# A change to a kernel

A Trainium2 kernel in raw Bass. Each change is traced through the code before it is run; then its result is given, and at the end why.

## The inputs

From the reference program:

~~~python
kernel_name = 'mk_decoder_postln_d4_seqx_r8_b21d94'
~~~

The reference program's inputs, by name, type and shape:

~~~text
x: float32 [8, 128, 512]
ctx_4096: float32 [8, 128, 512]
mask_BxSxS2_ff0: float32 [8, 128, 128]
L0_attn_wq: float32 [512, 512]
L0_attn_bq: float32 [512]
L0_attn_wk: float32 [512, 512]
L0_attn_bk: float32 [512]
L0_attn_wv: float32 [512, 512]
L0_attn_bv: float32 [512]
L0_attn_wl: float32 [512, 512]
L0_attn_bl: float32 [512]
L0_xattn_Wq: float32 [4096, 512]
L0_xattn_Wk: float32 [1024, 512]
L0_xattn_Wv: float32 [1024, 512]
L0_xattn_Wd: float32 [512, 4096]
L0_ffn_Wq: float32 [64, 512]
L0_ffn_Wr: float32 [48, 64]
L0_ffn_aux_keys: float32 [128, 64]
L0_ffn_aux_values: float32 [128, 512]
L0_ffn_Wvd: float32 [32, 512]
L0_ffn_Wvu: float32 [512, 32]
L0_ffn_Wu1: float32 [128, 512]
L0_ffn_bu1: float32 [128]
L0_ffn_Wu2: float32 [1, 128]
L0_ffn_bu2: float32 [1]
L0_ffn_gate_w1: float32 []
L0_ffn_gate_bias: float32 []
L0_ffn_log_rel: float32 [128]
L1_attn_Wq: float32 [512, 512]
L1_attn_Wk: float32 [512, 128]
L1_attn_Wv: float32 [512, 128]
L1_attn_Wo: float32 [512, 512]
L1_xattn_wq: float32 [512, 4096]
L1_xattn_wk: float32 [512, 1024]
L1_xattn_wv: float32 [512, 1024]
L1_xattn_wo: float32 [4096, 512]
L1_ffn_W_base: float32 [512, 512]
L1_ffn_b_base: float32 [512]
L1_ffn_W_gate: float32 [8, 512]
L1_ffn_W_thr: float32 [1, 512]
L1_ffn_b_thr: float32 [1]
L1_ffn_A: float32 [8, 16, 512]
L1_ffn_B: float32 [8, 512, 16]
L2_attn_Wq: float32 [512, 512]
L2_attn_bq: float32 [512]
L2_attn_Wk: float32 [512, 512]
L2_attn_bk: float32 [512]
L2_attn_Wv: float32 [512, 512]
L2_attn_bv: float32 [512]
L2_attn_Wo: float32 [512, 512]
L2_attn_bo: float32 [512]
L2_ffn_W_base: float32 [512, 512]
L2_ffn_b_base: float32 [512]
L2_ffn_W_router: float32 [8, 512]
L2_ffn_A: float32 [8, 16, 512]
L2_ffn_B: float32 [8, 512, 16]
L3_attn_Wqkv: float32 [512, 384]
L3_attn_bqkv: float32 [384]
L3_attn_Wo: float32 [128, 512]
L3_attn_bo: float32 [512]
L3_xattn_Wq: float32 [1536, 512]
L3_xattn_Wk: float32 [384, 512]
L3_xattn_Wv: float32 [384, 512]
L3_xattn_Wo: float32 [512, 1536]
L3_ffn_W_base: float32 [512, 512]
L3_ffn_b_base: float32 [512]
L3_ffn_W_router: float32 [8, 512]
L3_ffn_A: float32 [8, 16, 512]
L3_ffn_B: float32 [8, 512, 16]
~~~

## The kernel

This version passes the check below. Parts that the changes do not touch are left out, as marked.

~~~python
from contextlib import ExitStack
import numpy as np
import concourse.bass as bass
from concourse import mybir
F32 = mybir.dt.float32
BF16 = mybir.dt.bfloat16
ALU = mybir.AluOpType
ACT = mybir.ActivationFunctionType
AX = mybir.AxisListType
P = 128
B = 8
D = 512
KC = D // P
T = B * P
HALF = T // 2
NEG = -1e30
EPS = 1e-5
class Signal:
    def __init__(self, nc, stack, name, step=1):
        self.sem, self.step = stack.enter_context(nc.semaphore(name)), step
        self.count = self.base = 0
    def __call__(self, n):
        return self.sem, self.base + self.step * n
    def one(self):
        self.count += self.step
        return self.sem, self.step
    def all(self):
        return self.sem, self.count
    def close(self):
        self.base = self.count
def spread(t, n, at=1):
    if at == 1:
        return t.rearrange("p (o m) -> p o m", o=1).broadcast_to((t.shape[0], n, t.shape[1]))
    return t.rearrange("p (m o) -> p m o", o=1).broadcast_to((t.shape[0], t.shape[1], n))
def four(t):
    return t.rearrange("p (a n) -> p a n", a=4)
def rows_of(b):
    return slice(b * P, (b + 1) * P)
def build(nc, dram, out):
    with ExitStack() as stack:
        PE, AC, DV, PO, SP = nc.tensor, nc.scalar, nc.vector, nc.gpsimd, nc.sync
        engines = (PE, AC, DV, PO)
        signals = []
        def signal(name, step=1):
            signals.append(Signal(nc, stack, name, step))
            return signals[-1]
        def sbuf(name, shape, scope=stack, kind=F32):
            return scope.enter_context(nc.sbuf_tensor(name, shape, kind))
# ... lines 49 to 51 left out
        arenas = [sbuf(f"weights{n}", [P, 9240]) for n in range(2)]
        banks = stack.enter_context(nc.psum_tensor("banks", [P, 8, 512], F32))
        psum = [banks[:, n, :] for n in range(8)]
        const = sbuf("const", [P, dram["const"].shape[1]])
        ident = const[:, 0:P]
# ... lines 57 to 69 left out
        dve_step, pool_step = signal("dve_step"), signal("pool_step")
        moments, rstd, normed, x_turned, xT_here = (Signal(nc, stack, n) for n in ("moments", "rstd", "normed", "x_turned", "xT_here"))
        def then(instruction):
            instruction.then_inc(*dve_step.one())
            DV.wait_ge(*dve_step.all())
        class Arena:
            def __init__(self, stage):
                self.memory, self.here, self.at = arenas[stage % 2], weights_in[stage % 2], 0
            def place(self, rows, cols):
                view = self.memory[0:rows, self.at:self.at + cols]
                self.at += cols
                assert self.at <= self.memory.shape[1]
                return view
# ... lines 83 to 92 left out
        def low_consts():
            PO.wait_ge(*const_in.all())
            PO.tensor_copy(low_ident[:, :], ident)
            PO.tensor_copy(low_causal[:, :, :], spread(causal, 2)).then_inc(*low_here.one())
        stats = sbuf("norm_stats", [P, B, 6])
        mean_var = sbuf("norm_mv", [P, B, 2])
        spreads, inverse = sbuf("norm_spread", [P, B]), sbuf("norm_rs", [P, B])
        class Norm:
# ... lines 101 to 107 left out
            def normed(self, b):
                return normed.sem, self.first + b + 1
            def here(self, b):
                return xT_here.sem, self.first_turned + b + 1
            def stats(self, b, added):
                DV.wait_ge(*added)
                then(DV.bn_stats(stats[:, b, :], x[:, b, :]))
                DV.bn_aggr(mean_var[:, b, :], stats[:, b, :]).then_inc(*moments.one())
            def root(self, b):
                PO.wait_ge(moments.sem, self.first + b + 1)
                PO.tensor_tensor(spreads[:, b:b + 1], mean_var[:, b, 1:2], eps_row[:, 0:1], ALU.add).then_inc(*pool_step.one())
                PO.wait_ge(*pool_step.all())
                PO.tensor_tensor(inverse[:, b:b + 1], spreads[:, b:b + 1], minus_half_row[:, 0:1], ALU.pow).then_inc(*rstd.one())
            def scale(self, b):
                DV.wait_ge(rstd.sem, self.first + b + 1)
                DV.tensor_scalar(x[:, b, :], x[:, b, :], mean_var[:, b, 0:1], inverse[:, b:b + 1], ALU.subtract, ALU.mult).then_inc(*normed.one())
            def turn(self, b):
                PE.wait_ge(*self.normed(b))
                if b >= self.depth:
                    PE.wait_ge(*self.here(b - self.depth))
                for k in range(KC):
                    mm = PE.transpose(psum[self.banks[b]][:, rows_of(k)], x[:, b, rows_of(k)], ident)
                mm.then_inc(*x_turned.one())
            def copy(self, b):
                AC.wait_ge(x_turned.sem, self.first_turned + b + 1)
                AC.activation(xT[:, :, rows_of(b)], four(psum[self.banks[b]][:, :]), ACT.Copy).then_inc(*xT_here.one())
# ... lines 134 to 138 left out
        HEADS, HD, QUARTERS, QT_ = 32, 16, 4, T // 4
# ... lines 140 to 149 left out
        def load_heads(stage):
            a = Arena(stage)
            v = {}
            for c, n in enumerate("qkv"):
                v[n] = a.place(P, KC * D).rearrange("p (k n) -> p k n", k=KC)
                SP.dma_start(v[n], dram[f"L0_attn_w{n}"]).then_inc(*h_w_in[c].one())
                SP.dma_start(xT[:, :, c * QT_:(c + 1) * QT_], dram["xT"][:, :, c * QT_:(c + 1) * QT_]).then_inc(*xT_in[c].one())
                if c == 0:
                    v["bias"] = a.place(P, 12).rearrange("p (k n) -> p k n", k=3)
                    SP.dma_start(v["bias"], dram["L0_attn_b"]).then_inc(*h_bias_in.one())
            SP.dma_start(xT[:, :, 3 * QT_:], dram["xT"][:, :, 3 * QT_:]).then_inc(*xT_in[3].one())
            SP.dma_start(const[:, :], dram["const"]).then_inc(*const_in.one())
# ... lines 162 to 165 left out
        def between_heads(stage, load_next, v):
            norm = Norm((2, 3))
            with ExitStack() as scope:
                q16 = x[:, 4:8, :].rearrange("p b (h t) -> p (b h) t", t=64)
                K = sbuf("k_blocks", [P, 4, HEADS, PITCH], scope)
                V = sbuf("v_blocks", [P, 4, V1, PITCH], scope)
                E = [sbuf(f"E{n}_s0", [P, 16, 32], scope) for n in range(4)]
                PT = [sbuf(f"PT{n}_s0", [P, 16, 32], scope) for n in range(4)]
# ... lines 174 to 186 left out
                def sp_heads():
# ... lines 188 to 198 left out
                    def load_v(q):
# ... lines 200 to 202 left out
                        for j in range(4):
                            SP.dma_start(V[in32(j), j, 0:HD, 0:64], v_view[q, j]).then_inc(*h_v_in.one())
# ... lines 205 to 211 left out
                    for q in range(2):
                        load_qk(q + 1)
                        if q == 0:
                            SP.dma_start(x[:, 0:4, :], dram["x"][:, 0:4, :]).then_inc(*rows_in.one())
# ... lines 216 to 222 left out
                    SP.dma_start(v["late_rows"], dram["x"][:, 4:8, :]).then_inc(*late_rows_in.one())
                    following = load_next()
                    return following
                def pe_heads():
                    def jobs(q, ms):
                        for m in ms:
# ... lines 229 to 231 left out
                            if q == 0 and m % 2 == 0:
                                PE.wait_ge(*h_w_in[m // 2].all())
                            if m == 0:
                                PE.wait_ge(*xT_in[q].all())
# ... lines 236 to 259 left out
                    def turn_back(q):
                        PE.wait_ge(*const_in.all())
                        PE.wait_ge(*h_o(4 * q + 4))
                        for d in range(HD):
                            to = psum[(4 if q == 3 else 0) + d // 8]
# ... lines 265 to 288 left out
                def act_heads():
                    for q in range(QUARTERS):
                        for n in range(4):
                            AC.wait_ge(*h_centred(4 * q + n + 1))
                            AC.activation(E[n][:, :, :], E[n][:, :, :], ACT.Exp).then_inc(*h_exp.one())
                    for b in range(B):
                        norm.copy(b)
                def dve_heads():
                    def drains(q, ms):
                        for m in ms:
                            n = 6 * q + m
                            to, source = v["staged"][m], psum[4 + n % 4].rearrange("p (o n) -> p o n", o=2)
# ... lines 301 to 307 left out
                            else:
                                for o in range(2):
                                    ins = DV.tensor_scalar(to[:, o, :].rearrange("p (j r i) -> p r j i", j=4, r=4), source[:, o, :].rearrange("p (r j i) -> p r j i", r=4, j=4),
                                                           v["bias"][:, 2, 2 * (m % 2) + o:2 * (m % 2) + o + 1], None, ALU.add)
                            ins.then_inc(*h_drained.one())
                    def centre(q):
                        for n in range(4):
# ... lines 315 to 319 left out
                            DV.tensor_tensor(E[n][:, :, :], tiles, spread(small[n][:, 0, :], 32, at=2), ALU.subtract).then_inc(*h_centred.one())
                    def turn(q):
                        for n in range(4):
                            DV.wait_ge(*h_exp(4 * q + n + 1))
                            if q:
                                DV.wait_ge(*h_mix(4 * (q - 1) + n + 1))
                            DV.transpose(PT[n][:, :, :].rearrange("p i n -> p (i n)"), E[n][:, :, :].rearrange("p i n -> p (i n)")).then_inc(*h_pt.one())
# ... lines 327 to 336 left out
                    def add(q):
                        DV.wait_ge(*(rows_in if q < 2 else late_rows_in).all())
                        DV.wait_ge(*h_back(q + 1))
                        if q == 2:
                            DV.wait_ge(*h_score(16))
                        for half in range(2):
                            b = 2 * q + half
                            rows = x[:, b, :] if q < 2 else v["late_rows"][:, b - 4, :]
                            DV.tensor_tensor(x[:, b, :].rearrange("p (h d) -> p h d", d=HD), turned_back(q, half),
                                             rows.rearrange("p (h d) -> p h d", d=HD), ALU.add).then_inc(*h_sum.one())
                    def normalise(bs):
                        for b in bs:
                            norm.stats(b, h_sum(b + 1))
                        for b in bs:
                            norm.scale(b)
# ... lines 352 to 357 left out
                    for q in range(3):
                        centre(q)
                        drains(q + 1, range(4, 5))
                        turn(q)
# ... lines 362 to 371 left out
                    turn(3)
# ... lines 373 to 377 left out
                def pool_heads():
                    PO.memset(V[:, :, :, :], 0.0).then_inc(*pool_step.one())
                    PO.wait_ge(*pool_step.all())
                    for j in range(4):
                        ins = PO.memset(V[in32(j), j, HD, :], 1.0)
                    ins.then_inc(*pool_step.one())
                    PO.wait_ge(*pool_step.all())
                    PO.memset(K[:, 2:4, :, :], 0.0).then_inc(*h_clear.one())
                    for b in range(B):
                        norm.root(b)
                following = sp_heads()
                pe_heads()
                act_heads()
                dve_heads()
# ... lines 392 to 398 stand in the diff
        x_prob, x_pturn, x_pt = (signal(f"cross_{n}") for n in ("probs", "probs_turned", "pt_here"))
        x_mix, x_ot, x_out, x_sum = (signal(f"cross_{n}") for n in ("mixed", "ot_here", "out_product", "x_added"))
        def load_cross_qkv(layer, views, g):
            for name in ("wq", "wk", "wv"):
                SP.dma_start(views[name][g % 2], dram[f"{layer}_x{name}"][g]).then_inc(*xwqkv_in[g % 2].one())
        def load_cross(stage, free):
            layer = {1: "L0", 4: "L1"}[stage]
            if free:
                SP.wait_ge(*free)
# ... lines 408 to 426 stand in the diff
                V = [sbuf(f"V{n}_{stage}", [P, B, P], scope) for n in range(2)]
                turned = [sbuf(f"turned{n}_{stage}", [P, 4, P], scope) for n in range(2)]
                S = [sbuf(f"S{n}_x{stage}", [P, 4, P], scope) for n in range(3)]
# ... lines 430 to 436 stand in the diff
                def jobs_at(step, part):
                    g, b = divmod(step, B)
                    if g + 1 >= G8:
                        return []
                    plan = plans[g]
                    first = NJ - sum(plan[b:])
                    mine = [(g + 1, i) for i in range(first, first + plan[b])]
                    return mine[:1] if part == 0 else mine[1:]
# ... lines 445 to 450 left out
                    at = jobs.index(i)
                    return (g, jobs[at - 2]) if at >= 2 else (g - 1, i + NJ - 2)
                def head_of(i):
                    return 0 if i < 4 else (i - 4) // 2
                def half_of(i):
# ... lines 456 to 469 stand in the diff
                        if i == 0:
                            PE.wait_ge(xwqkv_in[g % 2].sem, qkv_base[g % 2] + 48 * (g // 2 + 1))
                        last = behind(g, i)
                        if last[0] >= 0:
                            if is_value(last[1]):
# ... lines 475 to 477 left out
                        if is_value(i):
                            half = i - 4
                            for b in range(4 * half, 4 * half + 4):
                                for k in range(KC):
                                    mm = PE.matmul(bank[:, rows_of(b % 4)], ctxT[:, k, rows_of(b)], views["wv"][g % 2][:, k, :], start=k == 0, stop=k == KC - 1)
                            mm.then_inc(*xv_mm.one())
                        else:
                            source = ctxT if i < 2 else xT
                            if g == 0 and i in (2, 3):
                                PE.wait_ge(*before.here(4 * (i - 2) + 3))
                            for k in range(KC):
# ... lines 489 to 494 stand in the diff
                        job(0, i)
                    before.turn(B - 1)
                    for i in order[2:]:
                        job(0, i)
                    for i in range(2):
                        job(1, i)
                    for step in range(units + 3):
                        if step < units:
# ... lines 503 to 507 left out
                                PE.wait_ge(*x_masked(u - 1))
                            for h in range(4):
                                mm = PE.matmul(psum[2 + u % 2][:, rows_of(h)], QT[g % 2][:, h, rows_of(b)], KT[g % 2][:, rows_of(b)], start=True, stop=True)
                            mm.then_inc(*x_score.one())
                        for j in jobs_at(step, 0):
                            job(*j)
# ... lines 514 to 534 stand in the diff
                            PE.wait_ge(*x_pt(u + 1))
                            if b == 0:
# ... lines 537 to 547 stand in the diff
                        if g >= 2:
                            AC.wait_ge(*x_mix(B * (g - 1)))
                        AC.wait_ge(*xv_mm(2 * g + half + 1))
                        AC.activation(V[g % 2][:, 4 * half:4 * half + 4, :], four(psum[i % 2][:, :]), ACT.Copy).then_inc(*xv_here.one())
                    AC.wait_ge(*before.added)
                    for i in range(NJ):
                        if is_value(i):
                            value_copy(0, i)
                    for step in range(units + 3):
                        if step < units:
                            u = step
                            s, e, sm = S[u % 3], E[u % 3], small[u % 3]
# ... lines 560 to 562 left out
                            for j in range(4):
                                ins = AC.activation(e[:, j, :], s[:, j, :], ACT.Exp, bias=sm[:, 0, j:j + 1], scale=1.0, accum_out=sm[:, 1, j:j + 1])
                            ins.then_inc(*x_exp.one())
                        for j in jobs_at(step, 0):
                            if is_value(j[1]):
                                value_copy(*j)
                        if 2 <= step < units + 2:
                            u = step - 2
# ... lines 571 to 586 stand in the diff
                    def rope(g, i):
                        j, bank, dst = roped_index(g, i), psum[i % 2], roped_to(g, i)
                        t = turned[j % 2]
                        if i == 0 and g >= 2:
                            DV.wait_ge(*x_score(B * (g - 1)))
                        DV.wait_ge(*x_proj(j + 1))
                        if j >= 2:
                            DV.wait_ge(*x_roped(j - 1))
# ... lines 595 to 600 stand in the diff
                    for i in range(NJ):
                        if not is_value(i):
                            rope(0, i)
                    for i in range(2):
                        rope(1, i)
                    for step in range(units + 3):
                        if step < units:
                            u = step
                            s, e, sm = S[u % 3], E[u % 3], small[u % 3]
                            DV.wait_ge(*x_score(u + 1))
                            if u >= 3:
                                DV.wait_ge(*x_exp(u - 2))
                            mask = spread(causal, 4) if stage == 1 else spread(views["mask"][:, u % B, :], 4)
# ... lines 614 to 648 stand in the diff
                act_cross()
                dve_cross()
                pool_cross()
            return close(norm, x_sum.all())
        SLOTS, BOT, RD, VB = 128, 64, 48, 32
# ... lines 654 to 657 left out
        def load_slots(stage, free):
# ... lines 659 to 662 left out
            return v, a.here.all()
        def slots(stage, before, v, here):
            norm = Norm((2, 3))
            TANH = float(np.sqrt(2.0 / np.pi))
            with ExitStack() as scope:
                G = sbuf("G", [P, KC, 2 * SLOTS], scope)
                values = sbuf("slot_values", [SLOTS, D], scope)
# ... lines 670 to 673 left out
                hid, poly = (sbuf(f"slot_{n}", [P, 2, HALF], scope) for n in ("hidden", "poly"))
                sc, at, rep, E, ET = (sbuf(f"slot_{n}", [P, B, SLOTS], scope) for n in ("scores", "attn", "rest", "E", "ET"))
# ... lines 676 to 678 left out
                def half_of(n):
                    return slice(n * HALF, (n + 1) * HALF)
                def four_batches(n):
                    return slice(4 * n, 4 * n + 4)
                def scores_of(b, which):
                    return psum[b // 2].rearrange("p (c s n) -> p c s n", c=2, s=2)[:, :, which, :]
                def pe_slots():
# ... lines 686 to 689 left out
                    def scores(b):
                        for k in range(KC):
                            mm = PE.matmul(psum[b // 2][:, b % 2 * 256:(b % 2 + 1) * 256], xT[:, k, rows_of(b)], G[:, k, :], start=k == 0, stop=k == KC - 1)
                        mm.then_inc(*g_scores.one())
                    def mix(n):
                        PE.wait_ge(*g_exp(n + 1))
                        for b in range(4 * n, 4 * n + 4):
                            mm = PE.transpose(psum[6 + n][:, rows_of(b % 4)], E[:, b, :], ident)
# ... lines 698 to 703 left out
                    PE.wait_ge(*before.added)
# ... lines 705 to 709 left out
                    for k in range(KC):
                        mm = PE.matmul(psum[3][:, rows_of(k)], v["Wq"][:, rows_of(k)], v["aux_keysT"], start=True, stop=True)
# ... lines 712 to 714 left out
                    before.turn(B - 1)
# ... lines 716 to 718 left out
                    for k in range(KC):
                        mm = PE.matmul(psum[2][:, rows_of(k)], v["Wq"][:, rows_of(k)], H[:, :], start=True, stop=True)
# ... lines 721 to 746 left out
                def act_slots():
# ... lines 748 to 750 left out
                    def tanh(n):
                        AC.wait_ge(*g_gate_dve(n + 1))
                        AC.activation(poly[:, n, :], poly[:, n, :], ACT.Tanh, scale=TANH).then_inc(*g_gate_act.one())
# ... lines 754 to 758 left out
                    def turned(n):
                        AC.wait_ge(*g_turn(n + 1))
                        AC.activation(ET[:, four_batches(n), :], four(psum[6 + n]), ACT.Copy).then_inc(*g_et.one())
                    AC.wait_ge(*before.added)
# ... lines 763 to 766 left out
                    AC.activation(G[:, :, SLOTS:], four(psum[3]), ACT.Copy).then_inc(*g_prep_act.one())
                    hidden(0)
                    AC.wait_ge(*g_prep_mm(6))
                    AC.activation(values[:, :], psum[7][:, :], ACT.Copy).then_inc(*g_prep_act.one())
# ... lines 771 to 775 left out
                    AC.activation(gate[:, :], gate[:, :], ACT.Tanh, scale=0.5).then_inc(*g_gate_act.one())
                    turned(0)
                    AC.wait_ge(*g_gate_dve(6))
                    AC.activation(gate[:, :], gate[:, :], ACT.Tanh, scale=0.5).then_inc(*g_gate_act.one())
# ... lines 780 to 783 left out
                def pool_slots():
                    PO.wait_ge(*before.added)
                    PO.memset(ones_sq[:, :], 1.0).then_inc(*g_double.one())
                    for b in range(B):
                        PO.wait_ge(*before.here(b))
                        PO.tensor_tensor(x[:, b, :], x[:, b, :], x[:, b, :], ALU.add).then_inc(*g_double.one())
                    for b in range(B):
                        norm.root(b)
                def dve_slots():
# ... lines 793 to 819 left out
                    def add(n):
                        for b in range(4 * n, 4 * n + 4):
                            if b >= 2:
                                norm.scale(b - 2)
                            DV.wait_ge(*g_mix(b + 1))
                            DV.wait_ge(*g_double(b + 2))
                            DV.scalar_tensor_tensor(x[:, b, :], psum[4 + b % 2][:, :], coef[:, b:b + 1], x[:, b, :], ALU.mult, ALU.add).then_inc(*g_sum.one())
                            norm.stats(b, g_sum(b + 1))
                    DV.wait_ge(*before.added)
# ... lines 829 to 837 left out
                    DV.tensor_copy(G[:, :, 0:SLOTS], four(psum[2])).then_inc(*g_prep_dve.one())
# ... lines 839 to 882 left out
        def load_experts(stage, free):
            SP.wait_ge(*free)
            a = Arena(stage)
            layer = {5: "L1", 8: "L2", 11: "L3"}[stage]
# ... lines 887 to 895 left out
        def experts(stage, before, parts, here):
            norm = Norm((1,) if stage != 11 else ())
            pairs = B // 2
            with ExitStack() as scope:
# ... lines 900 to 908 left out
                def pe_experts():
# ... lines 910 to 925 left out
                    PE.wait_ge(*before.added)
# ... lines 927 to 947 left out
                def act_experts():
                    AC.wait_ge(*before.added)
                    for i in range(pairs):
# ... lines 951 to 961 left out
                        AC.activation(hwT[:, :, :], psum[0][:, 0:2 * P].rearrange("p (c n) -> p c n", c=2), ACT.Copy).then_inc(*e_copied.one())
# ... lines 963 to 965 left out
                def pool_experts():
                    PO.wait_ge(*before.added)
                    PO.wait_ge(*here)
                    for b in range(B):
                        PO.wait_ge(*before.here(b))
                        PO.tensor_tensor(x[:, b, :], x[:, b, :], parts["bias"], ALU.add).then_inc(*e_biased.one())
                    for b in range(B):
                        norm.root(b)
                def dve_experts():
                    def softmax_input(i):
# ... lines 976 to 991 left out
                        DV.tensor_tensor(logits[:, :, :], logits[:, :, :], every(top), ALU.subtract).then_inc(*e_exp_in.one())
# ... lines 993 to 1017 left out
                    def add(i):
                        for b in (2 * i, 2 * i + 1):
                            DV.wait_ge(*e_biased(b + 1))
                            DV.wait_ge(*e_raised(b + 1))
                            DV.tensor_tensor(x[:, b, :], base_bank(b)[:, :], x[:, b, :], ALU.add).then_inc(*e_sum.one())
                        for b in (2 * i, 2 * i + 1):
                            norm.stats(b, e_sum(b + 1))
                    def scale(i):
                        for b in (2 * i, 2 * i + 1):
                            norm.scale(b)
# ... lines 1028 to 1054 left out
        def feature_attention(stage, before, ctx, here):
            norm = Norm((3,))
            scale = float(P) ** -0.5
            units = B * KC
            with ExitStack() as scope:
                E = [sbuf(f"E_feature{n}", [P, D], scope) for n in range(4)]
                PT = [sbuf(f"PT_feature{c}", [P, KC, D], scope) for c in range(2)]
# ... lines 1062 to 1150 left out
        def single_head(stage, before, v, here):
            norm = Norm((0, 1))
            scale = float(P) ** -0.5
            with ExitStack() as scope:
                QK = sbuf("QK9", [P, 2, T], scope)
                V = sbuf("V9", [P, B, P], scope)
                E = [sbuf(f"E{n}_9", [P, 4, P], scope) for n in range(2)]
                small = [sbuf(f"sm{n}_9", [P, 4, 4], scope) for n in range(2)]
                PT = [sbuf(f"PT{n}_9", [P, 4, P], scope) for n in range(2)]
                OT = [sbuf(f"OT{n}_9", [P, 4, P], scope) for n in range(2)]
# ... lines 1161 to 1254 left out
                    def add(b):
                        DV.wait_ge(*o_biased(b + 1))
                        DV.wait_ge(*o_out(b + 1))
                        DV.tensor_tensor(x[:, b, :], psum[4 + b % 2][:, :], x[:, b, :], ALU.add).then_inc(*o_sum.one())
                        norm.stats(b, o_sum(b + 1))
# ... lines 1260 to 1293 left out
        def load_latent(stage, free):
            SP.wait_ge(*free)
            a = Arena(stage)
            views = {"wk": a.place(P, KC * 4 * H96).rearrange("p (k n) -> p k n", k=KC)}
# ... lines 1298 to 1304 left out
        def latent(stage, before, views, here):
            norm = Norm((2, 3))
            scale = float(H96) ** -0.5
            units, halves = B * G4, 2 * G4
            with ExitStack() as scope:
                QT = [sbuf(f"QT{c}_10", [H96, 4, HALF], scope) for c in range(2)]
                KT = sbuf("KT10", [H96, G4, B, 2, P], scope)
                V = [sbuf(f"V{c}_10", [P, 2, 4, H96], scope) for c in range(2)]
                E = [sbuf(f"E{n}_10", [P, 4, 2 * P], scope) for n in range(3)]
                small = [sbuf(f"sm{n}_10", [P, 4, 4], scope) for n in range(3)]
                PT = sbuf("PT10", [P, 2, 4, P], scope)
                OT = [sbuf(f"OT{n}_10", [P, 3, P], scope) for n in range(2)]
# ... lines 1317 to 1321 left out
                first = len(jobs)
# ... lines 1323 to 1333 left out
                def jobs_at(step, part):
                    q, i = divmod(step, 4)
                    if q + 1 >= halves:
                        return []
                    start = first if q == 0 else first + 11 + 5 * (q - 1)
                    plan = (3, 3, 3, 2) if q == 0 else (2, 1, 1, 1)
                    mine = list(range(start + sum(plan[:i]), start + sum(plan[:i + 1])))
                    return mine[:1] if part == 0 else mine[1:]
# ... lines 1342 to 1353 left out
                def pe_latent():
                    def job(n):
                        kind, q, at, _ = jobs[n]
# ... lines 1357 to 1359 left out
                        if kind == "k":
                            tile, s = at
                            source = xT if s else ctxT
# ... lines 1363 to 1371 left out
                        else:
                            source = xT if at else ctxT
# ... lines 1374 to 1463 left out
                def act_latent():
# ... lines 1465 to 1470 left out
                    for step in range(units + 3):
                        if step < units:
# ... lines 1473 to 1477 left out
                            for j in range(4):
                                source = psum[j // 2][:, j % 2 * 256:(j % 2 + 1) * 256]
# ... lines 1480 to 1538 left out
                wqv_base, wo_base = [s.count - 32 for s in l_wqv_in], [s.count - 16 for s in l_wo_in]
# ... lines 1540 to 1545 left out
        HEADS, HD = 32, 16
# ... lines 1547 to 1564 left out
        def small_attention(stage, before, v, here):
# ... lines 1566 to 1569 left out
            with ExitStack() as scope:
# ... lines 1571 to 1573 left out
                V = [sbuf(f"V{c}_{stage}", [P, kv, 32], scope) for c in range(2)]
                OT = [sbuf(f"OT{c}_{stage}", [P, 4, P], scope) for c in range(2)]
# ... lines 1576 to 1579 left out
                E = [sbuf(f"E{n}_s{stage}", [P, 8, P], scope) for n in range(2)]
                top = [sbuf(f"top{n}_s{stage}", [P, 8], scope) for n in range(2)]
                PT = [sbuf(f"PT{n}_s{stage}", [P, 8, P], scope) for n in range(2)]
# ... lines 1583 to 1609 left out
                def pe_small():
# ... lines 1611 to 1624 left out
                    def product(b, kind):
                        free(b, kind)
                        if kind == "q":
                            PE.wait_ge(*before.here(b))
                            for t in range(4):
                                for k in range(KC):
                                    mm = PE.matmul(work[:, rows_of(t)], v["Wq"][:, k, rows_of(t)], xT[:, k, rows_of(b)], start=k == 0, stop=k == KC - 1)
                            mm.then_inc(*s_q.one())
                        elif kind == "k":
                            for t in range(kt):
                                for k in range(KC):
                                    mm = PE.matmul(work[:, rows_of(t)], v["Wk"][:, k, rows_of(t)], xT[:, k, rows_of(b)], start=k == 0, stop=k == KC - 1)
                            if rotary:
                                for k in range(KC):
                                    mm = PE.matmul(work[:, P:2 * P], xT[:, k, rows_of(b)], v["Wv"][:, k, :], start=k == 0, stop=k == KC - 1)
                            mm.then_inc(*s_k.one())
                        elif kind == "v":
                            for k in range(KC):
                                mm = PE.matmul(work, xT[:, k, rows_of(b)], v["Wv"][:, k, :], start=k == 0, stop=k == KC - 1)
                            mm.then_inc(*s_v.one())
                        elif kind == "turn_q":
                            PE.wait_ge(*s_raw(b + 1))
                            PE.wait_ge(*s_qcos(b + 1))
                            PE.matmul(work, turn16, raw[:, :, :], start=True, stop=True).then_inc(*s_rq.one())
                        elif kind == "turn_k":
                            PE.wait_ge(*s_kraw(b + 1))
                            PE.wait_ge(*s_v_here(b + 1))
                            PE.wait_ge(*s_kcos(b + 1))
                            PE.matmul(work[:, 0:P], turn16, kraw[:, :], start=True, stop=True).then_inc(*s_rk.one())
                        elif kind == "out":
                            if b + 2 < B:
                                PE.wait_ge(*(s_qsin if rotary else s_roped)(b + 3))
                            else:
                                PE.wait_ge(*(s_ksin if rotary else s_v_here)(B))
                                PE.wait_ge(*(norm.here(b - 1) if rotary else s_sum(b)))
                            PE.wait_ge(*s_divided(4 * b + 4))
                            for k in range(KC):
                                mm = PE.matmul(work, OT[b % 2][:, k, :], v["Wo"][:, k, :], start=k == 0, stop=k == KC - 1)
                            mm.then_inc(*s_out.one())
# ... lines 1664 to 1755 left out
                def dve_small():
# ... lines 1757 to 1767 left out
                    def values(b, product, bias):
                        if b >= 2:
                            DV.wait_ge(*s_mix(4 * b - 4))
                        for par in range(2):
                            to = V[b % 2][:, :, :].rearrange("p (h o) d -> p h o d", o=2)[:, :, par, HD * par:HD * par + HD]
                            source = product.rearrange("p (h o d) -> p h o d", o=2, d=HD)[:, :, par, :]
# ... lines 1774 to 1884 left out
        norm, ready = between_heads(0, lambda: load_cross(1, None), *ready)
        for stage, (_, run) in enumerate(plan):
# ... lines 1887 to 1924 left out
def layout(i):
# ... lines 1926 to 1928 left out
    for layer, stage in (("L1", 5), ("L2", 8), ("L3", 11)):
        f = f"{layer}_ffn_"
        a[f + "W_base"] = chunks(i[f + "W_base"].T)
        low = i[f + "A"].reshape(P, D).T
# ... lines 1933 to 1940 left out
    for layer, names, flip in (("L0", ("Wq", "Wk", "Wv", "Wd"), True), ("L1", ("wq", "wk", "wv", "wo"), False)):
# ... lines 1942 to 1955 left out
    for layer, heads, w in (("L1", [4 * j + t for j, t in places], i["L1_attn_Wo"]),
                            ("L2", [8 * t + j for j, t in places], i["L2_attn_Wo"].T)):
# ... lines 1958 to 1983 left out
def kernel(**inputs):
# ... lines 1985 to 1988 left out
    dram = {k: nc.dram_tensor(f"in_{k}", v.shape, mybir.dt.from_np(v.dtype), kind="ExternalInput").ap() for k, v in arrays.items()}
# ... lines 1990 to 1993 left out
~~~

## The check

Each version is built for the chip and then run in the instruction-level simulator with its race detector on. The run must end, and the outputs must be finite and agree with the reference within bounds. A version can fail by a data race, a semaphore race, a deadlock, NaN or inf, wrong values, a read of memory that it has not written, or a refusal by the build. The simulator fills memory that was never written with NaN and refuses most reads of bytes that still belong to an earlier tile.

## Change 1, to the kernel above

~~~diff
--- before.py
+++ after.py
@@ -392,7 +392,8 @@
                 pool_heads()
             return close(norm, h_sum.all()), following
         G8 = 8
-        xwqkv_in, xwo_in = [signal(f"cross_wqkv_in{n}", 16) for n in range(2)], signal("cross_wo_in", 16)
+        xwqkv_in, xwo_in = [signal(f"cross_wqkv_in{n}", 16) for n in range(2)], [signal(f"cross_wo_in{n}", 16) for n in range(2)]
+        xwo_sums, x_ot_sums = signal("cross_wo_sums"), signal("cross_ot_sums")
         x_proj, x_cos, x_roped = signal("cross_projected"), signal("cross_cos_taken"), signal("cross_roped")
         xv_mm, xv_here = signal("cross_v_product"), signal("cross_v_here")
         x_score, x_masked, x_top, x_exp = (signal(f"cross_{n}") for n in ("scored", "masked", "top", "exped"))
@@ -408,19 +409,22 @@
             a = Arena(stage)
             if stage == 1:
                 SP.dma_start(ctxT[:, :, :], dram["ctxT"]).then_inc(*ctx_in.one())
+            rest = arenas[1 - stage % 2][:, 9240 - 5120:9240]
             views = {name: [a.place(P, KC * n).rearrange("p (k n) -> p k n", k=KC) for _ in range(2)] for name, n in (("wq", D), ("wk", P), ("wv", P))}
-            views["wo"] = a.place(P, 4 * D).rearrange("p (k n) -> p k n", k=4)
+            views["wo"] = [t.rearrange("p (k n) -> p k n", k=4) for t in (a.place(P, 4 * D), rest[:, 0:4 * D])]
+            views["wo_sums"] = rest[:, 4 * D:8 * D].rearrange("p (s k n) -> p s k n", s=4, k=2)
+            views["ot_sums"] = rest[:, 8 * D:10 * D].rearrange("p (s k n) -> p s k n", s=4, k=2)
             for g in range(2):
                 load_cross_qkv(layer, views, g)
-            SP.dma_start(views["wo"], dram[f"{layer}_xwo"][0]).then_inc(*xwo_in.one())
+            SP.dma_start(views["wo"][0], dram[f"{layer}_xwo"][0]).then_inc(*xwo_in[0].one())
             if stage == 4:
                 views["mask"] = a.load("mask")
             return layer, views, a.here.all()
         def cross(stage, before, layer, views, here):
             norm = Norm((0, 1))
-            wo = views["wo"]
+            wo, WS, OS = views["wo"], views["wo_sums"], views["ot_sums"]
             units = B * G8
-            qkv_base, wo_base = [s.count - 48 for s in xwqkv_in], xwo_in.count - 16
+            qkv_base, wo_base = [s.count - 48 for s in xwqkv_in], [xwo_in[0].count - 16, xwo_in[1].count]
             with ExitStack() as scope:
                 QT = [sbuf(f"QT{n}_{stage}", [P, 4, T], scope) for n in range(2)]
                 KT = [sbuf(f"KT{n}_{stage}", [P, T], scope) for n in range(2)]
@@ -430,7 +434,7 @@
                 E = [sbuf(f"E{n}_x{stage}", [P, 4, P], scope) for n in range(3)]
                 small = [sbuf(f"sm{n}_x{stage}", [P, 3, 4], scope) for n in range(3)]
                 PT = [sbuf(f"PT{n}_{stage}", [P, 4, P], scope) for n in range(2)]
-                OT = [sbuf(f"OT{n}_{stage}", [P, 4, P], scope) for n in range(2)]
+                OT = [sbuf(f"OT{n}_{stage}", [P, 2, 4, P], scope) for n in range(2)]
                 NJ, NR = 12, 10
                 order = (0, 1, 4, 5, 2, 3, 6, 7, 8, 9, 10, 11)
                 plans = [(0, 2, 2, 2, 2, 1, 1, 0)] + [(2, 2, 2, 2, 2, 1, 1, 0)] * (G8 - 2)
@@ -456,14 +460,31 @@
                     return slice(HALF, T) if i % 2 else slice(0, HALF)
                 def roped_to(g, i):
                     return KT[g % 2][:, half_of(i)] if i < 2 else QT[g % 2][:, head_of(i), half_of(i)]
+                pairs = units // 2 - 1
+                turns = (("P1", "P2"), ("P6", "P4"), ("P7", "P5"), ("P3",))
+                NT, NA, added_at = len(turns), 6, (0, 2, 3, 5)
+                def turn_at(step, part):
+                    q = (step - 4) // 2
+                    return [(q, 2 * (step % 2) + part)] if 0 <= q < pairs else []
+                def plain_at(step):
+                    u = step - 3
+                    return u if 2 * pairs <= u < units else None
+                def outs(q):
+                    return NT * q
+                def wo_here(g):
+                    return xwo_in[g % 2].sem, wo_base[g % 2] + 16 * (g // 2 + 1)
+                normed_at = {units - 2: (0,), units - 1: (1,), units: (2,), units + 1: (3,), units + 2: (4, 5)}
                 def sp_cross():
                     for g in range(G8):
                         if g + 2 < G8:
                             SP.wait_ge(*x_proj(NR * (g + 1)))
                             load_cross_qkv(layer, views, g + 2)
+                        if g == 1:
+                            SP.wait_ge(*before.added)
+                        if g >= 2:
+                            SP.wait_ge(*x_out(outs(4 * (g - 1))))
                         if g:
-                            SP.wait_ge(*x_out(B * g))
-                            SP.dma_start(wo, dram[f"{layer}_xwo"][g]).then_inc(*xwo_in.one())
+                            SP.dma_start(wo[g % 2], dram[f"{layer}_xwo"][g]).then_inc(*xwo_in[g % 2].one())
                 def pe_cross():
                     def job(g, i):
                         bank = psum[i % 2]
@@ -489,6 +510,34 @@
                                 weight = views["wk"][g % 2][:, k, :] if i < 2 else views["wq"][g % 2][:, k, rows_of(head_of(i))]
                                 mm = PE.matmul(bank[:, :], weight, source[:, k, half_of(i)], start=k == 0, stop=k == KC - 1)
                             mm.then_inc(*x_proj.one())
+                    def products(q, turn):
+                        g = q // 4
+                        if turn == 0:
+                            PE.wait_ge(*wo_here(g))
+                            PE.wait_ge(*x_ot(2 * q + 2))
+                        if turn == 1:
+                            PE.wait_ge(*xwo_sums(g + 1))
+                            PE.wait_ge(*x_ot_sums(q + 1))
+                        if NA * q + added_at[turn]:
+                            PE.wait_ge(*x_sum(NA * q + added_at[turn]))
+                        for name in turns[turn]:
+                            mm = product(q, name)
+                        mm.then_inc(*x_out.one())
+                    def product(q, name):
+                        o, w = OT[q % 2], wo[q // 4 % 2]
+                        left, right = {
+                            "P1": (o[:, 0, 0:2, :], w[:, 0:2, 0:HALF // 2]),
+                            "P2": (o[:, 0, 2:4, :], w[:, 2:4, 0:HALF // 2]),
+                            "P3": (OS[:, 3], w[:, 2:4, HALF // 2:HALF]),
+                            "P4": (o[:, 1, 2:4, :], WS[:, 3]),
+                            "P5": (OS[:, 0], WS[:, 0]),
+                            "P6": (OS[:, 1], WS[:, 1]),
+                            "P7": (OS[:, 2], WS[:, 2])}[name]
+                        first = name in ("P1", "P2", "P4", "P5")
+                        to = psum[6 if name in ("P1", "P6", "P7") else 7][:, 0:HALF // 2]
+                        for k in range(2):
+                            mm = PE.matmul(to, left[:, k, :], right[:, k, :], start=first and k == 0, stop=k == 1, skip_group_check=name in ("P6", "P7", "P3"))
+                        return mm
                     PE.wait_ge(*before.added)
                     PE.wait_ge(*ctx_in.all())
                     for i in order[:2]:
@@ -514,21 +563,13 @@
                         if 2 <= step < units + 2:
                             u = step - 2
                             PE.wait_ge(*x_prob(u + 1))
-                            if u >= 2:
-                                PE.wait_ge(*x_pt(u - 1))
+                            if u:
+                                PE.wait_ge(*x_pt(u))
                             for h in range(4):
-                                mm = PE.transpose(psum[4 + u % 2][:, rows_of(h)], E[u % 3][:, h, :], ident)
+                                mm = PE.transpose(psum[4][:, rows_of(h)], E[u % 3][:, h, :], ident)
                             mm.then_inc(*x_pturn.one())
-                        if step >= 3:
-                            u = step - 3
-                            if u % B == 0:
-                                PE.wait_ge(xwo_in.sem, wo_base + 16 * (u // B + 1))
-                            PE.wait_ge(*x_ot(u + 1))
-                            if u:
-                                PE.wait_ge(*x_sum(u))
-                            for h in range(4):
-                                mm = PE.matmul(psum[7][:, :], OT[u % 2][:, h, :], wo[:, h, :], start=h == 0, stop=h == 3)
-                            mm.then_inc(*x_out.one())
+                        for j in turn_at(step, 0):
+                            products(*j)
                         if 2 <= step < units + 2:
                             u = step - 2
                             g, b = divmod(u, B)
@@ -537,11 +578,21 @@
                                 PE.wait_ge(*xv_here(2 * (g + 1)))
                             if u:
                                 PE.wait_ge(*x_ot(u))
-                            PE.matmul(psum[6][:, :], V[g % 2][:, b, :], PT[u % 2][:, :, :], start=True, stop=True).then_inc(*x_mix.one())
+                            PE.matmul(psum[5][:, :], V[g % 2][:, b, :], PT[u % 2][:, :, :], start=True, stop=True).then_inc(*x_mix.one())
                         for j in jobs_at(step, 1):
                             job(*j)
-                        if step >= units - 4:
-                            norm.turn(step - (units - 4))
+                        for j in turn_at(step, 1):
+                            products(*j)
+                        u = plain_at(step)
+                        if u is not None:
+                            PE.wait_ge(*x_ot(u + 1))
+                            PE.wait_ge(*x_sum(NA * pairs + u - 2 * pairs))
+                            for h in range(4):
+                                mm = PE.matmul(psum[7][:, :], OT[u // 2 % 2][:, u % 2, h, :], wo[(G8 - 1) % 2][:, h, :], start=h == 0, stop=h == 3)
+                            mm.then_inc(*x_out.one())
+                        for b in normed_at.get(step, ()):
+                            norm.turn(b)
+                    norm.turn(B - 2)
                 def act_cross():
                     def value_copy(g, i):
                         half = i - 4
@@ -571,16 +622,17 @@
                             AC.wait_ge(*x_pturn(u + 1))
                             if u >= 2:
                                 AC.wait_ge(*x_mix(u - 1))
-                            AC.activation(PT[u % 2][:, :, :], four(psum[4 + u % 2][:, :]), ACT.Copy).then_inc(*x_pt.one())
+                            AC.activation(PT[u % 2][:, :, :], four(psum[4][:, :]), ACT.Copy).then_inc(*x_pt.one())
                             AC.wait_ge(*x_mix(u + 1))
-                            if u >= 2:
-                                AC.wait_ge(*x_out(u - 1))
-                            AC.activation(OT[u % 2][:, :, :], four(psum[6][:, :]), ACT.Copy).then_inc(*x_ot.one())
+                            if u >= 4 and u % 2 == 0:
+                                AC.wait_ge(*x_out(outs(u // 2 - 1)))
+                            AC.activation(OT[u // 2 % 2][:, u % 2, :, :], four(psum[5][:, :]), ACT.Copy).then_inc(*x_ot.one())
                         for j in jobs_at(step, 1):
                             if is_value(j[1]):
                                 value_copy(*j)
-                        if step >= units - 4:
-                            norm.copy(step - (units - 4))
+                        for b in normed_at.get(step, ()):
+                            norm.copy(b)
+                    norm.copy(B - 2)
                     norm.copy(B - 1)
                 def dve_cross():
                     lo, hi = slice(0, P // 2), slice(P // 2, P)
@@ -595,6 +647,33 @@
                         DV.tensor_tensor(t[hi, :, :], four(bank[lo, :]), spread(sin128[lo, :], 4), ALU.mult)
                         DV.tensor_tensor(t[lo, :, :], four(bank[hi, :]), spread(sin128[hi, :], 4), ALU.mult)
                         DV.tensor_tensor(four(dst), four(bank[:, :]), spread(cos128, 4), ALU.mult).then_inc(*x_cos.one())
+                    def ot_sums(q):
+                        o = OT[q % 2]
+                        DV.wait_ge(*x_ot(2 * q + 2))
+                        if q:
+                            DV.wait_ge(*x_out(outs(q)))
+                        a11, a12, a21, a22 = o[:, 0, 0:2, :], o[:, 0, 2:4, :], o[:, 1, 0:2, :], o[:, 1, 2:4, :]
+                        DV.tensor_tensor(OS[:, 0], a21, a22, ALU.add)
+                        then(DV.tensor_tensor(OS[:, 2], a11, a21, ALU.subtract))
+                        then(DV.tensor_tensor(OS[:, 1], OS[:, 0], a11, ALU.subtract))
+                        DV.tensor_tensor(OS[:, 3], a12, OS[:, 1], ALU.subtract).then_inc(*x_ot_sums.one())
+                    def add(q, turn):
+                        b = 2 * q % B
+                        low, high = slice(0, HALF // 2), slice(HALF // 2, HALF)
+                        first, second = psum[6][:, low], psum[7][:, low]
+                        upper, lower = x[:, b, :], x[:, b + 1, :]
+                        both = x[:, b:b + 2, :].rearrange("p b n -> p (b n)")[:, HALF // 2:3 * HALF // 2]
+                        adds = (((upper[:, low], first), (upper[:, low], second)),
+                                ((both.rearrange("p (c n) -> p c n", c=2), banks[:, 6:8, low]),),
+                                ((lower.rearrange("p (c n) -> p c n", c=2), spread(first, 2)), (lower[:, high], second)),
+                                ((upper[:, high], second),))[turn]
+                        DV.wait_ge(*x_out(outs(q) + turn + 1))
+                        for n, (to, source) in enumerate(adds, NA * q + added_at[turn]):
+                            if n:
+                                DV.wait_ge(*x_sum(n))
+                            DV.tensor_tensor(to, source, to, ALU.add).then_inc(*x_sum.one())
+                        if q >= units // 2 - 4 and turn >= 2:
+                            norm.stats(b + 3 - turn, x_sum(n + 1))
                     DV.wait_ge(*before.added)
                     if stage == 4:
                         DV.wait_ge(*here)
@@ -614,35 +693,61 @@
                             DV.scalar_tensor_tensor(s[:, :, :], four(psum[2 + u % 2][:, :]), P ** -0.5, mask, ALU.mult, ALU.add).then_inc(*x_masked.one())
                             DV.wait_ge(*x_masked(u + 1))
                             DV.tensor_reduce(sm[:, 0, :], s[:, :, :], AX.X, ALU.max, negate=True).then_inc(*x_top.one())
-                        if step >= units - 4:
-                            norm.scale(step - (units - 4))
+                        for b in normed_at.get(step, ()):
+                            norm.scale(b)
+                        if step >= 4 and step % 2 == 0 and step // 2 - 2 < pairs:
+                            ot_sums(step // 2 - 2)
                         for j in jobs_at(step, 0):
                             if not is_value(j[1]):
                                 rope(*j)
+                        if not jobs_at(step, 0):
+                            for j in turn_at(step, 0):
+                                add(*j)
                         if step < units:
                             DV.wait_ge(*x_exp(u + 1))
                             then(DV.reciprocal(sm[:, 2, :], sm[:, 1, :]))
                             DV.tensor_tensor(e[:, :, :], e[:, :, :], spread(sm[:, 2, :], P, at=2), ALU.mult).then_inc(*x_prob.one())
-                        if step >= 3:
-                            u = step - 3
-                            b = u % B
-                            DV.wait_ge(*x_out(u + 1))
-                            DV.tensor_tensor(x[:, b, :], psum[7][:, :], x[:, b, :], ALU.add).then_inc(*x_sum.one())
-                            if u >= units - B:
-                                norm.stats(b, x_sum(u + 1))
+                        if jobs_at(step, 0):
+                            for j in turn_at(step, 0):
+                                add(*j)
                         for j in jobs_at(step, 1):
                             if not is_value(j[1]):
                                 rope(*j)
+                        for j in turn_at(step, 1):
+                            add(*j)
+                        u = plain_at(step)
+                        if u is not None:
+                            n = outs(pairs) + u - 2 * pairs
+                            DV.wait_ge(*x_out(n + 1))
+                            n = NA * pairs + u - 2 * pairs
+                            DV.tensor_tensor(x[:, u % B, :], psum[7][:, :], x[:, u % B, :], ALU.add).then_inc(*x_sum.one())
+                            norm.stats(u % B, x_sum(n + 1))
+                    norm.scale(B - 2)
                     norm.scale(B - 1)
                 def pool_cross():
+                    def wo_sums(g):
+                        PO.wait_ge(*wo_here(g))
+                        if g:
+                            PO.wait_ge(*x_out(outs(4 * g - 1) + 3))
+                        w = wo[g % 2]
+                        b11, b12, b21, b22 = w[:, 0:2, 0:HALF // 2], w[:, 0:2, HALF // 2:HALF], w[:, 2:4, 0:HALF // 2], w[:, 2:4, HALF // 2:HALF]
+                        PO.tensor_tensor(WS[:, 0], b12, b11, ALU.subtract)
+                        PO.tensor_tensor(WS[:, 2], b22, b12, ALU.subtract).then_inc(*pool_step.one())
+                        PO.wait_ge(*pool_step.all())
+                        PO.tensor_tensor(WS[:, 1], b22, WS[:, 0], ALU.subtract).then_inc(*pool_step.one())
+                        PO.wait_ge(*pool_step.all())
+                        PO.tensor_tensor(WS[:, 3], b21, WS[:, 1], ALU.subtract).then_inc(*xwo_sums.one())
                     PO.wait_ge(*before.added)
                     for g in range(G8):
                         for i in range(NJ):
+                            if g and i == 7:
+                                wo_sums(g - 1)
                             if not is_value(i):
                                 j, dst = roped_index(g, i), four(roped_to(g, i))
                                 PO.wait_ge(*x_cos(j + 1))
                                 PO.tensor_tensor(dst, dst, turned[j % 2][:, :, :], ALU.add).then_inc(*x_roped.one())
-                    for b in range(B):
+                    wo_sums(G8 - 1)
+                    for b in (1, 0, 3, 2, 5, 4, 6, 7):
                         norm.root(b)
                 sp_cross()
                 pe_cross()
~~~

### Trace

Step 1. The diff, in order.
- Signals: `xwo_in` becomes two; `xwo_sums` and `x_ot_sums` are new.
- `load_cross`: `rest` is columns 4120..9240 of the other arena. It holds `wo[1]` (2048), `wo_sums` (2048) and `ot_sums` (1024).
- `cross`: names WS and OS, and a pair of `wo_base`.
- OT gains a dimension of 2, so it grows by 4 KiB in all.
- Helpers: `pairs` = 31, turns, `plain_at`, `normed_at`. SP loads of `wo[g % 2]` get new gates.
- PE: `products` into banks 6 and 7; transposes into bank 4 only; mix into bank 5; plain products for units 62 and 63; norm turns from `normed_at`.
- ACT: PT read from bank 4, OT from bank 5, a new OT reuse wait, `norm.copy` from `normed_at`.
- DVE: `ot_sums`, `add`, stats in a new order, `norm.scale` from `normed_at`.
- Pool: `wo_sums`, and root order (1, 0, 3, 2, 5, 4, 6, 7).

Step 2. Is the arithmetic right? OS0 = a21+a22, OS1 = OS0-a11, OS2 = a11-a21, OS3 = a12-OS1. WS0 = b12-b11, WS1 = b22-WS0, WS2 = b22-b12, WS3 = b21-WS1. Turn 0 adds P1 and P2 to upper low. Turn 1 adds P1+P6 to upper high and P4 to lower low. Turn 2 adds P1+P6+P7 to both lower halves and P5 to lower high. Turn 3 adds P5+P3 to upper high. That is Winograd's form with the sign of P4 folded into WS3, so the four blocks are right.

Step 3. Do the accumulations survive? P1, P2, P4 and P5 carry `start`. P6 and P7 follow P1 in bank 6, and P3 follows P5 in bank 7, each with the start flag off. The Trainium skill's PSUM page says a start clears bits over the whole bank; no other start falls in bank 6 between P1 and P7, nor in bank 7 between P5 and P3. The adds hold.

Step 4. Can PE write bank 6 or 7 while DVE reads it? Turn 1 waits for x_sum 6q+2, turn 2 for 6q+3, turn 3 for 6q+5, and the next pair's turn 0 for 6(q+1). These cover 2, 1, 2 and 1 adds. The plain units wait for 186 and 187, and 6*31 = 186. `PE.wait_ge(*x_sum(NA * q + added_at[turn]))` closes it. Each DVE add has one PSUM operand, and `both` is a contiguous [P, 512] viewed as [P, 2, 256], matching `banks[:, 6:8, low]`.

Step 5. Banks 4 and 5 single-buffered: the transpose of u waits for `x_pt(u)`, and the mix of u for `x_ot(u)`, so each earlier copy has finished.

Step 6. OT reuse: u=4 writes OT[0] after x_out 4, all of pair 0; u=62 writes OT[1] after x_out 120, all through pair 29. Turn 1 waited for `x_ot_sums(q + 1)`, so DVE's reads of OT are covered too. `ot_sums(q)` waits for x_out 4q before overwriting OS. OS0 carries no increment, but OS2 behind it on the same queue does, and `then` waits for that one; the Vector page has one intervening DVE op remove the stale read. Closed.

Step 7. The wo loads: g=2 overwrites `wo[0]` after x_out 16, pairs 0 to 3. Those include turn 1, which waited for `xwo_sums(1)`, so Pool's read is covered as well. `wo_here(7)` asks `xwo_in[1]` for base+64, and the loads g=1, 3, 5, 7 give 64. One load per semaphore is in flight.

Step 8. Does Pool stall in a cycle? `wo_sums(g-1)` sits before i=7 of group g, roped at step 8g-5 part 1. For g=2 it needs x_out 4*3+3 = 15, pair 3 turn 2, at step 11 part 0. PE issues that before job i=7 of step 11, and its needs (adds of step 10) do not wait for i=7. The sums of group 1 are wanted at step 12 part 1. For g=1, `wo_sums(0)` needs only the first load. No cycle appears. WS overwriting waits for turn 2, the last reader of WS.

Step 9. The other arena: `wo[1]`, WS and OS are written only after `before.added`. How many columns the next stage's early load takes there is in left-out lines, as is the SBUF total.

Step 10. The norm hand-off. Stats for q=28 (b=0) run at step 61: turn 2 calls `norm.stats(b + 3 - turn, ...)` with 1, then turn 3 calls it with 0. So moments reaches first+1 for row block 1 and first+2 for row block 0. Pool's `root(1)` waits for first+2, meaning both; `root(0)` waits for first+1, already met. Are the moments safe? Yes, because of the swapped order.

Step 11. What does that swap do to rstd? `root(1)` finishes first and raises rstd to first+1; `root(0)` raises it to first+2. DVE at step 62 takes `normed_at[units - 2]` = (0,), and `norm.scale(0)` does `DV.wait_ge(rstd.sem, self.first + b + 1)`, that is first+1. The increment of `root(1)` satisfies it. The instruction then reads `inverse[:, 0:1]`, which `root(0)` has still to write with its `ALU.pow`.

Step 12. Does another wait order them? Between stats(0) at step 61 and scale(0) at step 62, DVE waits for x_score, x_exp and its own x_masked. PE and ACT raise the first two, and nothing there waits for rstd. Group 8 has no jobs, so no x_roped wait arises. Pool's `root(0)` follows `root(1)` on the same queue, after the increment that releases DVE, and itself contains a wait on `pool_step` between add and pow. Nothing orders Pool's write of `inverse[0]` with DVE's read. The same holds for scale(2) with root(3), and scale(4) with root(5). scale(1), 3, 5, 6 and 7 are sound.

Step 13. Which class comes first? `inverse` was written by the previous norm, so an early read gives an old finite value, not NaN; wrong values would be the consequence. The rstd increments all come from Pool in order, so the semaphore itself is not raced. The accesses to `inverse[0]` are unordered on every schedule, which the race detector would report before outputs are compared.

Step 14. Weighing: the arithmetic, banks, OT, OS, WS and loads close. Only left-out sizes stay open. The certain fault is the swapped root order against a count-based wait in `scale`, met first at step 62 of stage 1. The forecast is a data race on `inverse` between Pool and DVE.

Verdict before the run: it fails with a data race (chance of passing: 5 in 100).

### Result

The version failed with a data race.

~~~text
RaceCondition: Single-core race (core 0)
WRITE(norm_rs) without proper synchronization with prior op READ(norm_rs) which is DVE instruction #932, but this WRITE is only synchronized with DVE instructions through #929.
Prior Instruction I-6382 : DVE TensorScalarPtr wait:S[rstd]>=9 out=[dt.float32@x_set:[[4096, 128], [1, 512]]] in=[dt.float32@x_set:[[4096, 128], [1, 512]], dt.float32@norm_mv_set:[[16, 128], [1, 1]], dt.float32@norm_rs_set:[[8, 128], [1, 1]]] op0=AluOpType.subtract reverse0=False op1=AluOpType.mult reverse1=False apply_transpose=False is_tensor_scalar_addr=False is_scalar_tensor_tensor=False is_tensor_tensor_scan=False negate_second_output=False  update:S[normed]++1
Current Instruction I-6717 :  PL TensorTensor wait:S[pool_step]>=28 out=[dt.float32@norm_rs_set:[[8, 128], [1, 1]]] in=[dt.float32@norm_spread_set:[[8, 128], [1, 1]], dt.float32@const_set+1048:[[1056, 128], [1, 1]]] op=AluOpType.pow  update:S[rstd]++1
~~~

## Trying a fix

Steps 10 to 12 found it: DVE's `rstd>=9` is `scale(0)` with first = 8, and Pool's `pow` into `norm_rs` is `root(0)`. Statistics and roots must run in row order; reordering only the roots would break the `moments` wait. This mends blocks 2 and 4 too.

~~~diff
--- before.py
+++ after.py
@@ -673,6 +673,7 @@
                                 DV.wait_ge(*x_sum(n))
                             DV.tensor_tensor(to, source, to, ALU.add).then_inc(*x_sum.one())
-                        if q >= units // 2 - 4 and turn >= 2:
-                            norm.stats(b + 3 - turn, x_sum(n + 1))
+                        if q >= units // 2 - 4 and turn == 3:
+                            for row in (b, b + 1):
+                                norm.stats(row, x_sum(n + 1))
                     DV.wait_ge(*before.added)
                     if stage == 4:
@@ -748,5 +749,5 @@
                                 PO.tensor_tensor(dst, dst, turned[j % 2][:, :, :], ALU.add).then_inc(*x_roped.one())
                     wo_sums(G8 - 1)
-                    for b in (1, 0, 3, 2, 5, 4, 6, 7):
+                    for b in range(B):
                         norm.root(b)
                 sp_cross()
~~~

Statistics of both rows follow turn 3, so `moments`, `rstd` and `scale` all count in row order. Turn 3's last add precedes both in DVE's queue, and pairs 28, 29 and 30 still finish at steps 61, 63 and 65, before their scales at 62, 64 and 66. No count or space changes. The risk is a fault hidden later, chiefly the next stage's early load into `rest`, whose size is left out. Chance of passing: 87 in 100.

The patched version passed the check.

The pass confirms the cause, and the patch cures it: `moments` and `rstd` again count in row order. It gives up taking the odd row's statistics at turn 2; both rows now wait for turn 3. Row order is not the only cure: with the swapped orders kept, `scale` of rows 0, 2 and 4 could wait for `self.first + b + 2`, a count reached only after both roots of the pair. The two hunks were not tested alone, and the patched version was not run on a chip.

## Why change 1 failed

The rule is in the code: a counting semaphore gives the number of increments, not the row block that raised it. In the kernel before the change, statistics, roots and scales all ran in block order, so `self.first + b + 1` stood for block b. No other wait protected `inverse`.

A chip could give wrong values: engines are ordered only by semaphores, so DVE may take the previous norm's `inverse`.

The trace in hindsight. The forecast was right. Steps 11 and 12 decided it and hold: the first found the count that the wrong block could satisfy, the second that no other wait orders the pair. Step 10 had shown why the roots were swapped: the statistics themselves came out of block order, so a repair that restores row order has to move both.

Step 9 left the other arena's columns and the SBUF total open, since they rest on left-out lines. The failing run reached the race detector, so the build had accepted the SBUF total. The patched version leaves the arena columns and the shape of OT as the change made them, and it passed, which answers the question of the columns for the simulator.

To carry over. When a change reorders the producers of a counting semaphore, check for each consumer's wait that the increment of its own producer must be among those counted when the wait passes, not merely that the total matches.
